# A change to a kernel

A Trainium2 kernel in raw Bass for eight cores. Each change is traced through the code before it is run; then its result is given, and at the end why.

## The inputs

The reference program's inputs, by name, type and shape, before any split over the cores:

~~~text
L0_attn_x: float32 [4, 4096, 1024]
L0_attn_qW: float32 [4, 256, 256]
L0_attn_qb: float32 [4, 256]
L0_attn_kW: float32 [4, 256, 256]
L0_attn_kb: float32 [4, 256]
L0_attn_vW: float32 [4, 256, 256]
L0_attn_vb: float32 [4, 256]
L0_attn_oW: float32 [4, 256, 256]
L0_attn_ob: float32 [4, 256]
L0_attn_J: float32 [1024]
L0_ffn_weight: float32 [1024, 1024]
L0_ffn_bias: float32 [1024]
L1_attn_Wq: float32 [1024, 1024]
L1_attn_bq: float32 [1024]
L1_attn_Wk: float32 [1024, 128]
L1_attn_bk: float32 [128]
L1_attn_Wv: float32 [1024, 128]
L1_attn_bv: float32 [128]
L1_attn_Wo: float32 [1024, 1024]
L1_attn_bo: float32 [1024]
L1_ffn_W_r: float32 [1024, 1024]
L1_ffn_W_k: float32 [1024, 1024]
L1_ffn_W_v: float32 [1024, 1024]
L1_ffn_mu_r: float32 [1024]
L1_ffn_mu_k: float32 [1024]
~~~

## The kernel

This version passes the check below. Parts that the changes do not touch are left out, as marked.

~~~python
import numpy as np
import ml_dtypes
import contextlib
import concourse.bass as bass
import concourse.mybir as mybir
from concourse.bass_utils import run_bass_kernel_spmd
F32 = mybir.dt.float32
BF16 = mybir.dt.bfloat16
F32R = mybir.dt.float32r
I32 = mybir.dt.int32
AF = mybir.ActivationFunctionType
ALU = mybir.AluOpType
AX = mybir.AxisListType
MAGIC = float(np.float32(1.5 * 2 ** 23))
D = 1024
SEQ = 4096
SPAN = 2176
NSL = SPAN // 128
# ... lines 19 to 26 left out
TILES = [(2048, 128), (0, 512), (512, 512), (1024, 512), (1536, 512)]
NT = len(TILES)
STEPS = [(T, c, hh, s) for T, (a, w) in enumerate(TILES) for c in range(8) for hh in (0, 1)
         for s in range(16 * w // 512)]
NST = len(STEPS)
SPP = [32 * w // 512 for a, w in TILES]
BASE = [sum(8 * SPP[t] for t in range(T)) for T in range(NT + 1)]
# ... lines 34 to 38 left out
def q_tile(i):
    return (i + 1) % NT
# ... lines 41 to 46 left out
def b_plan():
    plan = {e: {} for e in ("pe", "dve", "act", "pool", "sp")}
    def put(e, it, *what):
        plan[e].setdefault(it, []).append(what)
    def phase(T, p):
        return BASE[T] + 16 * p
    def half(at, name, T, j, nh):
        ic = 0
# ... lines 55 to 60 left out
        for nh in range(2):
# ... lines 62 to 71 left out
        for nh in range(2):
# ... lines 73 to 84 left out
    for nh in range(2):
# ... lines 86 to 94 left out
    for R in range(2, NT):
        T = R - 1
        for j in range(4):
            first(T, R, j, 2 * j)
            quantised(T, j, phase(R, 2 * j + 5) + 6, phase(R, 2 * j + 6) + 6)
            at = phase(R, 10 + 2 * j)
# ... lines 101 to 107 stand in the diff
    L = NT - 1
    B = BASE[L]
# ... lines 110 to 116 stand in the diff
    put("pool", E + 1, "wk")
    put("pool", E + 24, "w1o")
    put("pool", E + 75, "wr")
    def prep(i, at):
        for n, e in enumerate(at):
            put("pe", e, "pre", *i, n)
            put("dve" if n == 1 else "act", e + 0.5, "prev", *i, n)
    def last(j, o, z1, n1, q, z2, n2):
# ... lines 125 to 127 left out
        for nh in range(2):
# ... lines 129 to 139 left out
        for nh in range(2):
# ... lines 141 to 144 left out
        put("sp", n2, "y2", L, j)
    last(0, E + 5, E + 8.6, E + 15.2, E + 24.2, E + 42.4, E + 54)
    last(1, E + 9, E + 12.2, E + 19.2, E + 33.8, E + 55, E + 66.6)
# ... lines 148 to 161 stand in the diff
        for it in sorted(plan[e]):
            seq.setdefault(int(it) if it < whole[e] else it, []).extend(plan[e][it])
        plan[e] = seq
# ... lines 165 to 167 left out
           "r": (23.47, 22.27), "sga": (23.03, 23.46), "k": (24.52, 25.33),
           "relu": (23.46, 24.72), "sq": (27.60, 27.92), "v": (26.12, 27.78),
           "u": (28.07, 28.91)}
# ... lines 171 to 176 stand in the diff
          "pool": ("resl", "res", "r3", "mix", "sq", "z4", "r4"), "sp": ("tp", "at", "xt", "st")}
def c_plan():
    plan = {}
    for e, names in ENGINE.items():
        seq = []
        for t in range(NSL):
            for name in names:
                if name in PAIR_AT:
                    seq += [(8 * t + p + PAIR_AT[name], name, t, p) for p in range(8)]
                elif name in HALF_AT:
# ... lines 187 to 192 stand in the diff
    def __init__(self, nc, stack, known):
        self.nc, self.stack, self.known = nc, stack, known
        self.handles, self.n, self.value = {}, {}, {}
    def handle(self, sem):
        if sem not in self.handles:
            self.handles[sem] = self.stack.enter_context(self.nc.semaphore("S_" + sem))
            self.n[sem] = 0
        return self.handles[sem]
    def up(self, sem, *key, by=1):
        h = self.handle(sem)
        self.n[sem] += by
        self.value[(sem,) + key] = self.n[sem]
        return h, by
    def at(self, sem, *key):
        if self.known and (sem,) + key not in self.known:
            raise KeyError((sem,) + key)
        return self.handle(sem), self.known.get((sem,) + key, 1)
def build_program(known):
    nc = bass.Bass("TRN2", target_bir_lowering=False, dynamic_dma_scratch_size=8192)
    def din(name, shape, dt=F32):
        return nc.dram_tensor(name, shape, dt, kind="ExternalInput").ap()
# ... lines 214 to 227 left out
    MUR = din("MUR", [128, 8]); MUK = din("MUK", [128, 8])
    BANDM = din("BANDM", [128, 384], BF16)
# ... lines 230 to 235 left out
    Y2SP = nc.dram_tensor("Y2SP", [SPAN, D], BF16, kind="Internal").ap()
    YOUT = nc.dram_tensor("YOUT", [SPAN, D], F32, kind="ExternalOutput").ap()
    stack = contextlib.ExitStack()
    with (
        nc.sbuf_tensor("TY2", [128, 20000], F32) as TY2t,
        nc.sbuf_tensor("TY3", [128, 19456], F32) as TY3t,
        nc.sbuf_tensor("TE", [128, 20480], BF16) as TEt,
        nc.sbuf_tensor("TX", [128, 5120], F32) as TXt,
        nc.sbuf_tensor("BIASB", [128, 64], F32) as BIASB_t,
        nc.sbuf_tensor("SMALL", [128, 192], F32) as SMALL_t,
        nc.sbuf_tensor("IDB", [128, 128], BF16) as IDB_t,
        nc.psum_tensor("PALL", [128, 4096], F32) as PALL_t,
        stack,
        nc.Block() as block,
    ):
        C = Counts(nc, stack, known)
        up, at = C.up, C.at
        TY2 = TY2t.ap(); TY3 = TY3t.ap(); TE = TEt.ap(); TX = TXt.ap()
        BIASB = BIASB_t.ap(); SMALL = SMALL_t.ap(); PALL = PALL_t.ap(); IDB = IDB_t.ap()
        def bview(t, byte_off, cols):
            return t.bitcast(BF16)[:, byte_off // 2:byte_off // 2 + cols]
        def fview(t, byte_off, cols):
            return t.bitcast(F32)[:, byte_off // 4:byte_off // 4 + cols]
        def PB(b, a, n, dt=None):
            if dt is not None:
                return PALL.bitcast(dt)[:, 1024 * b + a: 1024 * b + a + n]
            return PALL[:, 512 * b + a: 512 * b + a + n]
# ... lines 263 to 295 left out
        WB = bview(TE, 0, 8 * D)
        def EXPS(m):
            return bview(TE, 16384, RING * 1024)[:, (m % RING) * 1024:(m % RING + 1) * 1024]
# ... lines 299 to 305 stand in the diff
        FBB = TX[:, 4096:5120]
        def ATT(T, c):
# ... lines 308 to 315 left out
        def DEN1(T, c):
            return fview(TY2, 77952 + (0 if T else c % 4 * 512), TILES[T][1])
        def XDQ(T, j):
            return bview(TE, 36864, 1024) if T == "w" and j % 2 else XD
# ... lines 320 to 326 stand in the diff
            return "tmm" if T == NT - 1 else "tdm"
        def PBANK(T, nh):
            return 4 + nh if T == NT - 1 else 7 - nh
# ... lines 330 to 332 left out
        def WFF(T):
            return WB if T < NT - 1 else FWB
        W1QB = bview(TY3, 0, 8 * D)
        W1KB = bview(TY3, 16384, D)
# ... lines 337 to 344 stand in the diff
            return TY3.bitcast(BF16)[p0:p0 + np_, 28672 + a:28672 + a + n]
        def V1(kc, n=1):
            return bview(TE, 32768 + kc * 256, n * 128)
        def Q1(c, a, n, p0=0, np_=128):
            return TY2.bitcast(BF16)[p0:p0 + np_, c * SPAN + a:c * SPAN + a + n]
# ... lines 350 to 352 left out
        WVB = bview(TY3, 0, 8 * D)
# ... lines 354 to 364 left out
        B1BB, EX, RL, DF, MF = (fview(TX, 4096 * k, D) for k in range(5))
# ... lines 366 to 369 left out
        BAND = bview(TY3, 72192, 384)
        def EDGES(hh):
            return bview(TY3, 72192 + 128 * hh, 512).rearrange("p (x c) -> p x c", c=256)[64 * hh:64 * hh + 64, :, 0:64]
        MU = fview(TY3, 72960, 16)
# ... lines 374 to 376 left out
            return SMALL[:, 32 + (t % 2) * 16 + a:32 + (t % 2) * 16 + a + n]
        UNITS = a_units()
# ... lines 379 to 395 stand in the diff
            if j:
                return (T, j - 1)
            return (T - 1, TILES[T - 1][1] // 128 - 1) if T else ("w", 7)
        @block.sync
        def _(y):
            y.dma_start(out=SMALL[:, 0:8], in_=JV).then_inc(*up("jload", by=16))
            y.dma_start(out=SMALL[:, 8:16], in_=KB4).then_inc(*up("kb4", by=16))
            y.dma_start(out=SMALL[:, 48:56], in_=KB4S).then_inc(*up("kb4s", by=16))
            y.dma_start(out=SMALL[:, 16:24], in_=QB4).then_inc(*up("qb4", by=16))
            y.wait_ge(*at("x0", 0))
            y.dma_start(out=VBST, in_=VBI.broadcast_to([128, D])).then_inc(*up("vbst", by=16))
            y.dma_start(out=OBST, in_=OBI.broadcast_to([128, D])).then_inc(*up("obst", by=16))
# ... lines 408 to 419 left out
            def q_load(g):
                T, c, hh = HEADS[g]
                a, w = TILES[T]
                for p in (0, 64):
                    y.dma_start(out=QB(g, w, p, 64), in_=QD[c, 64 * hh:64 * hh + 64, a:a + w]
                                ).then_inc(*up("ql%d" % (g % 4), g, by=16))
            y.wait_ge(*at("qst0", NT - 1))
            y.wait_ge(*at("qst1", NT - 1))
            for g in range(4):
                q_load(g)
            for dst, src_ap in ((BIASB[:, 32:40], B1Q), (BIASB[:, 40:41], B1K)):
                y.dma_start(out=dst, in_=src_ap).then_inc(*up("b1", by=16))
            y.wait_ge(*at("obd"))
            y.wait_ge(*at("aev", UIDX[("k", 7, 1)], 3))
# ... lines 434 to 439 stand in the diff
                        if k[0] >= 4:
                            y.wait_ge(*at("quant", "w", k[0] - 4))
                        y.dma_start(out=Z(k[0]), in_=FW[128 * k[0]:128 * k[0] + 128, :]
                                    ).then_inc(*up("zl%d" % (k[0] % 4), "w", k[0], by=16))
                    elif name == "t":
                        T, j = k
                        y.wait_ge(*at("quant", T, j))
                        if T == "w":
                            dst = WB.rearrange("p (c o) -> p c o", o=D)[:, :, 128 * j:128 * j + 128]
                        else:
                            dst = XDT(T, j).rearrange("p (c o) -> p c o", o=128)
# ... lines 451 to 454 left out
                        y.dma_start_transpose(dst, XDQ(T, j)).then_inc(*up("tdmw%d" % (j % 2) if T == "w" else "tdm", T, j, by=16))
                    elif name == "y2":
# ... lines 457 to 471 stand in the diff
                    T, c, hh = heads[n]
                    row = SUMD[16 * T + 2 * c + hh, 0:TILES[T][1]].unsqueeze(0)
                    y.wait_ge(*at("den", T, c, hh))
                    y.dma_start(out=row, in_=DEN1(T, c)[64 * hh:64 * hh + 1, :]
                                ).then_inc(*up("rowst%d" % hh, T, c, by=16))
                beside(n)
                if n - 2 in heads:
# ... lines 479 to 481 left out
                    y.dma_start(out=DEN1(T, c)[64 * hh:64 * hh + 64, :], in_=row.broadcast_to([64, TILES[T][1]])
                                ).then_inc(*up("spread%d" % (2 * (c % 2) + hh), T, c, by=16))
# ... lines 484 to 487 left out
                if s == HSP[T] - 1 and g + 4 < len(HEADS):
                    y.wait_ge(*at("sc", n))
                    q_load(g + 4)
# ... lines 491 to 502 stand in the diff
                    if 8 * t + p >= 9:
                        y.wait_ge(*at("pvm", (8 * t + p - 9) // 8, 0))
                        y.wait_ge(*at("pvm", (8 * t + p - 9) // 8, 1))
                    y.dma_start_transpose(PT(t, p).rearrange("p (x q) -> p x q", q=128), PX(t, p)
                                          ).then_inc(*up("ptl%d" % (p % 4), t, p, by=16))
                    continue
                if name == "at":
# ... lines 510 to 514 left out
                    y.dma_start_transpose(AT1.rearrange("p (c n) -> p c n", n=128), ATM1).then_inc(*up("ate", t, by=16))
# ... lines 516 to 528 left out
        def _(g):
            def table(dst, W_ap, sem):
                g.dma_start(out=dst, in_=W_ap).then_inc(*up(sem, by=16))
            def x_load(i):
                dst = bview(TE, 16384, 4096) if i % 2 == 0 else bview(TY3, 65536, 4096)
# ... lines 534 to 563 left out
            def weight(dst, W_ap, sem):
                g.dma_start(out=dst.rearrange("p (c n) -> p c n", c=8), in_=W_ap.rearrange("(c p) n -> p c n", p=128)
                            ).then_inc(*up(sem, by=16))
            def beside(it):
                for name, *k in BP["pool"].get(it, ()):
# ... lines 569 to 587 left out
                    elif name == "fwst":
                        g.wait_ge(*at("tdmw1", "w", 7))
                        g.wait_ge(*at("tdmw0", "w", 6))
                        g.dma_start(out=FWD, in_=WB).then_inc(*up("fwst", by=16))
                    elif name == "wld":
# ... lines 593 to 595 left out
                        if which == "o":
                            cols = slice(512 * nh[0], 512 * nh[0] + 512)
                            g.wait_ge(*at("wost"))
                            if T:
                                g.wait_ge(*at("fmm", T - 1, TILES[T - 1][1] // 128 - 1, nh[0]))
                            g.dma_start(out=WB.rearrange("p (c n) -> p c n", n=D)[:, :, cols], in_=wide[1][:, :, cols]
                                        ).then_inc(*up("wld%d" % nh[0], T, which, by=16))
                        else:
                            g.wait_ge(*(at("omm", T, TILES[T][1] // 128 - 1, nh[0]) if T < NT - 1 else at("pv", NST - 1)))
                            for n in nh or (0, 1):
                                cols = slice(512 * n, 512 * n + 512)
                                g.dma_start(out=wide[0][:, :, cols], in_=wide[2][:, :, cols]
# ... lines 608 to 614 stand in the diff
                        r0 = TILES[T][0] + 128 * j
                        g.dma_start(out=ZC(T, j), in_=XST[r0:r0 + 128, :]
                                    ).then_inc(*up("zx%d" % (j if T else 3), T, j, by=16))
                    elif name == "w1qkv":
                        g.wait_ge(*at("sc", BASE[4] + 2 * SPP[4] - 1))
                        weight(W1QB, W1Q, "w1q")
                        g.wait_ge(*at("sc", BASE[4] + 3 * SPP[4] - 1))
                        weight(W1KB, W1K, "w1k")
                        weight(W1VB, W1V, "w1v")
                        g.dma_start(out=B1VB, in_=B1V.broadcast_to([128, 128])).then_inc(*up("b1v", by=16))
                    elif name == "w1o":
                        g.wait_ge(*at("omm", NT - 1, 3, 1))
                        weight(W1OB, W1O, "w1o")
                    elif name == "wk":
                        g.wait_ge(*at("pv", NST - 1))
                        g.wait_ge(*at("xb", NT - 1, 3))
                        weight(WKB, WKT, "wk")
                    else:
                        g.wait_ge(*at("fmm", NT - 1, 3, 1))
# ... lines 634 to 649 stand in the diff
                    g.wait_ge(*at("resl%d" % (t % 2), t))
                    g.tensor_tensor(Z3(t), Z3(t), B1BB, ALU.add).then_inc(*up("res", t))
                elif name == "mix":
                    new, old = X3T(t)[:, :, 16:144], X3T(t)[:, :, 15:143]
                    d3, m3 = (f.rearrange("p (c x) -> p c x", x=128) for f in (DF, MF))
                    g.wait_ge(*at("xte%d" % (t % 2), t))
# ... lines 656 to 663 stand in the diff
                    for i, (dst, name_) in enumerate(((XR, "rmm"), (XK, "kmm"))):
                        if i:
                            g.wait_ge(*at("mix", t, 0))
# ... lines 667 to 672 left out
                        g.tensor_tensor(dst.rearrange("p (c x) -> p c x", x=128), m3, old, ALU.add
                                        ).then_inc(*up("mix", t, i))
                elif name in ("r3", "r4"):
                    col = 141 if name == "r3" else 157
# ... lines 677 to 694 left out
        def _(s):
            s.wait_ge(*at("jred"))
            s.activation(SMALL[:, 32:40], SMALL[:, 24:32], AF.Sin, accum_out=SMALL[:, 40:41]).then_inc(*up("sin"))
            for u, (kind, i, h) in enumerate(UNITS):
# ... lines 699 to 701 left out
                col = 0 if kind == "q" else 8 if i < 4 else 42
                for j in range(4):
                    oc = h + 2 * j
                    s.wait_ge(*at("amm", u, j))
                    if j == 0:
                        s.wait_ge(*at("bias"))
# ... lines 708 to 710 left out
                    s.activation(SQ(h, j, n), PB(4 * (u % 2) + j, 0, n), AF.Square,
                                 bias=BIASB[:, col + oc:col + oc + 1]).then_inc(*up("sq", u, j))
                s.wait_ge(*at("ssum", u))
# ... lines 714 to 719 stand in the diff
                        s.wait_ge(*at("tmm", T, j))
# ... lines 721 to 746 stand in the diff
                beside(m)
                s.wait_ge(*at("sc", m))
                if m >= RING:
                    s.wait_ge(*at("pv", (m - RING) | 1))
                s.activation(EXPS(m), PB(2 * (m % 3), 0, 1024), AF.Exp, scale=0.125).then_inc(*up("exp", m))
# ... lines 752 to 760 stand in the diff
                        c = 2 * p + hh
                        if hh == 0 and 8 * t + p >= 4:
                            s.wait_ge(*at("ptl%d" % (p % 4), t if p > 3 else t - 1, (p - 4) % 8))
                        op = s.activation(PX(t, p)[:, hh * 384:hh * 384 + 384], PB(2 * (p % 2) + hh, 0, 384), AF.Exp,
                                          bias=NEGM(t, c, 1), scale=1.0, accum_out=DEN(t, 8 * hh + p, 1))
                    op.then_inc(*up("ex", t, p))
# ... lines 767 to 790 left out
        def _(v):
# ... lines 792 to 834 left out
            for u, (kind, i, h) in enumerate(UNITS):
# ... lines 836 to 876 left out
                col = 0 if kind == "q" else 8 if i < 4 else 42
# ... lines 878 to 891 left out
                for j in range(4):
                    oc = h + 2 * j
                    dst = KB(oc, 512 * i, n) if kind == "k" else QS(h, j, n)
# ... lines 895 to 931 left out
            def add_half(name, T, j, nh, mm, base_ready):
# ... lines 933 to 935 left out
                v.tensor_tensor(zh, PB(PBANK(T, nh), 0, 512), zh, ALU.add).then_inc(*up(name, T, j, nh))
            def stats(name, T, j, base, done):
                for nh in range(2):
                    v.wait_ge(*at(name, T, j, nh))
# ... lines 940 to 945 stand in the diff
                        quant(T, j, 0 if name == "qa" else 1)
                    elif name == "z1":
                        add_half("z1", T, j, k[0], "omm", ("xb", T, j))
# ... lines 949 to 955 left out
                    elif name == "z2":
                        add_half("z2", T, j, k[0], "fmm", ("xf", T, j))
# ... lines 958 to 977 stand in the diff
                            v.wait_ge(*at("y2sp", *prev_chunk(T, j)))
                        v.tensor_scalar(Y2O(T, j), ZC(T, j), SMALL[:, 172:173], SMALL[:, 173:174], ALU.subtract, ALU.mult
                                        ).then_inc(*up("n2", T, j))
            def head_out(T, c, hh):
# ... lines 982 to 984 left out
                v.wait_ge(*at("pv", HEND(T, c, hh)))
                v.tensor_scalar(DEN1(T, c)[lo:lo + 1, :], PB(6 + hh, 0, w)[64:65, :], SHIFT[64:65, :], None, ALU.mult
                                ).then_inc(*up("den", T, c, hh))
                v.tensor_scalar(NUM1(T, c)[lo:lo + 64, :], PB(6 + hh, 0, w)[0:64, :], SHIFT[0:64, :], None, ALU.mult
                                ).then_inc(*up("hd", T, c, hh))
            def pair_out(T, c):
# ... lines 991 to 999 left out
                elif old >= 0:
                    v.wait_ge(*at("omm", old // 8 + 1, 3, 1))
# ... lines 1002 to 1009 left out
                    pair_out(*pairs[n])
                beside(n)
# ... lines 1012 to 1021 stand in the diff
                    if t >= 2 and p == 0:
                        v.wait_ge(*at("ex", t - 2, 7))
                    v.tensor_reduce(NEGM(t, 2 * p, 2), s_, AX.X, ALU.max, negate=True).then_inc(*up("mx", t, p))
                elif name == "na":
                    nh, = k
                    if nh == NA_FIRST:
                        v.wait_ge(*at("ex", t, 7))
# ... lines 1029 to 1078 left out
        def _(t):
# ... lines 1080 to 1082 left out
            for u, (kind, i, h) in enumerate(UNITS):
# ... lines 1084 to 1096 left out
                for j in range(4):
                    if u >= 2:
                        t.wait_ge(*at("aev", u - 2, j))
                    dst = PB(4 * (u % 2) + j, 0, n)
# ... lines 1101 to 1110 left out
            bank = {4: ("exp", NST - 3), 5: ("exp", NST - 3), 6: ("aev", NU - 1, 3), 7: ("aev", NU - 1, 3)}
            def free(b):
                if bank[b]:
                    t.wait_ge(*at(*bank[b]))
# ... lines 1115 to 1129 left out
            def pv(m):
# ... lines 1131 to 1144 left out
                op.then_inc(*up("pv", m + 1))
                if last:
                    bank[6 + hh] = ("hd", T, c, hh)
            def product(name, T, j, nh, ics, lhs, weight, done):
# ... lines 1149 to 1151 left out
                for ic in range(*ics):
                    op = t.matmul(PB(b, 0, 512), lhs(ic), weight[:, ic * D + nh * 512:ic * D + nh * 512 + 512],
                                  start=(ic == 0), stop=(ic == 7))
# ... lines 1155 to 1160 stand in the diff
                        nh, *ics = part
                        if ics[0] == 0:
                            t.wait_ge(*at("wld%d" % nh, T, "o"))
# ... lines 1164 to 1167 left out
                    elif name == "t":
                        t.wait_ge(*at("quant", T, j))
                        t.wait_ge(*at("idb"))
                        free(4)
                        for c in range(8):
# ... lines 1173 to 1209 stand in the diff
                            t.wait_ge(*at("wld%d" % nh, T, "f"))
                            t.wait_ge(*at(TEV(T), T, j))
                        product("fmm", T, j, nh, ics, lambda ic: XDT(T, j)[:, 128 * ic:128 * ic + 128], WFF(T), "z2")
            t.wait_ge(*at("aev", NU - 2, 3))
            for n in range(NST + 8):
# ... lines 1215 to 1218 left out
                if n % 2 and 5 <= n < NST + 4:
                    pv(n - 5)
                beside(n)
# ... lines 1222 to 1232 stand in the diff
                free(b_)
                for ic in range(8):
                    op = t.matmul(PB(b_, 0, 512), lhs[:, 128 * ic:128 * ic + 128],
                                  weight[:, ic * D + nh * 512:ic * D + nh * 512 + 512], start=(ic == 0), stop=(ic == 7))
# ... lines 1237 to 1244 stand in the diff
                    if whole:
                        for hh in (0, 1):
                            t.matmul(PB(2 * p + hh, 0, 384), IDB, BAND, start=True, stop=False, skip_group_check=True)
# ... lines 1248 to 1262 left out
                elif name == "pv":
                    nh, = k
                    b_ = DENSE[(name, t_, nh)]
# ... lines 1266 to 1284 left out
                elif name == "k":
                    nh, = k
                    t.wait_ge(*at("mix", t_, 1))
                    t.wait_ge(*at("wk"))
                    b_ = DENSE[(name, t_, nh)]
# ... lines 1290 to 1294 left out
                    op.then_inc(*up("kmm", t_, nh))
                    bank[b_] = ("relu", t_, nh)
                else:
# ... lines 1298 to 1304 stand in the diff
def build():
    return build_program(build_program({})[1])[0]
def make_inputs(core, inp):
# ... lines 1308 to 1318 left out
    band = np.where((j >= i) & (j <= i + 255), 0.0, -1e30).astype(np.float32)
# ... lines 1320 to 1368 left out
~~~

## The check

Each version is built for the chip and then run in the instruction-level simulator with its race detector on. The run must end, and the outputs must be finite and agree with the reference within bounds. A version can fail by a data race, a semaphore race, a deadlock, NaN or inf, wrong values, a read of memory that it has not written, or a refusal by the build. The simulator fills memory that was never written with NaN and refuses most reads of bytes that still belong to an earlier tile.

## Change 1, to the kernel above

~~~diff
--- before.py
+++ after.py
@@ -101,7 +101,7 @@
             end = R == NT - 1 and j == 3
             second(T, R, j, 8 + 2 * j, phase(R, 9 + 2 * j) + 18.5, *((at + 3, at + 5, at + 6) if end else
                                                                       (at + 6, at + 9, at + 12)))
-            put("pool", at + (7 if end else 16), "xld", R, j)
+            put("pool", phase(R, 14) + 4 if end else at + 16, "xld", R, j)
         for nh in range(2):
             put("pool", phase(R, 6 + nh) + 19, "wld", T, "f", nh)
             put("pool", phase(R, 14 + nh) + 19, "wld", R, "o", nh)
@@ -110,7 +110,7 @@
     put("pool", B + 100, "w1qkv")
     put("sp", phase(L, 13) + 9, "x2", 4)
     put("sp", phase(L, 14) + 13, "x2", 0)
-    put("sp", phase(L, 15) + 9, "x2", 1)
+    put("sp", NST + 7.5, "x2", 1)
     E = NST + 8
     put("pool", E, "wld", L, "f")
     put("sp", E + 1, "x2", 2)
@@ -148,14 +148,10 @@
     last(2, E + 14, E + 16.2, E + 23.2, E + 45.4, E + 67.6, E + 70.6)
     last(3, E + 18, E + 20.2, E + 32.8, E + 58, E + 71.6, E + 76)
     prep((4, -1), [E + 0.5 * n for n in range(10)])
-    prep((0, -1), [E + e for e in (13.5, 17.5, 21.7, 23.5, 25.3, 27, 28.8, 30.6, 32.4, 38)])
-    prep((1, -1), [E + 40 + 2.1 * n for n in range(10)])
-    prep((2, -1), [E + 62.1 + 1.8 * n for n in range(10)])
-    for j in range(4):
-        e = E + 80 + 5 * j
-        put("pe", e, "yt", L, j)
-        put("act", e + 0.4, "yte", L, j)
-        prep((3, j), [e + 0.5 + 0.45 * n for n in range(10)])
+    prep((0, -1), [E + e for e in (4.6, 4.65, 4.7, 4.75, 4.8, 13.5, 17.5, 21.7, 23.5, 25.3)])
+    prep((1, -1), [E + e for e in (27, 28.8, 30.6, 32.4, 38, 40, 41.5, 43, 48, 49.5)])
+    put("sp", E + 50, "band")
+    put("sp", E + 55, "b1o")
     whole = {"pe": NST + 8, "dve": NST + 13, "act": NST, "pool": 0, "sp": NST + 8}
     for e in plan:
         seq = {}
@@ -171,6 +167,9 @@
 CHUNK_AT = {"resl": 4.14, "res": 8.97, "at": 10.43, "st3": 15.85, "r3": 17.52, "n3": 16.99,
             "xt": 17.96, "mix": 23.53, "sg1": 25.57, "sg2": 25.88, "z4": 34.31, "st4": 33.73,
             "r4": 36.52, "n4": 34.74, "st": 38.74}
+LATE_AT = {"x2": 8.2, "wv": (12.6, 16.4)}
+LATE = [(0.5 + 0.75 * n, 2, oc) for n, oc in enumerate(range(10))]
+LATE += [(9.3 + 0.8 * n, 3, oc) for n, oc in enumerate((2, 3, 4, 5, 6, 7, 8, 9, 0, 1))]
 ENGINE = {"pe": ("s", "pv", "o", "r", "k", "v"),
           "dve": ("mx", "na", "z3", "st3", "n3", "u", "st4", "n4"),
           "act": ("ex", "sga", "sg1", "sg2", "relu"),
@@ -187,6 +186,15 @@
                     seq += [(8 * t + HALF_AT[name][nh], name, t, nh) for nh in (0, 1)]
                 else:
                     seq.append((8 * t + CHUNK_AT[name], name, t))
+        for at, i, oc in LATE:
+            if e == "pe":
+                seq.append((at, "pre", i, -1, oc))
+            elif e == ("dve" if oc == 1 else "act"):
+                seq.append((at + 0.5, "prev", i, -1, oc))
+        if e == "sp":
+            seq.append((LATE_AT["x2"], "x2", 3))
+        elif e == "pool":
+            seq += [(LATE_AT["wv"][nh], "wv", nh) for nh in (0, 1)]
         plan[e] = [w[1:] for w in sorted(seq)]
     return plan
 class Counts:
@@ -299,7 +307,10 @@
         OBB = fview(TE, 28672, 1024)
         def QB(g, w, p0=0, np_=128):
             return TE[p0:p0 + np_, 16384 + g % 4 * 512:16384 + g % 4 * 512 + w]
+        LASTB = (NT - 1, TILES[-1][1] // 128 - 1)
         def ZC(T, j):
+            if (T, j) == LASTB:
+                return fview(TY3, 49152, 1024)
             return Z(3 if T == 0 else j)
         def Z(j):
             return TX[:, (j % 4) * 1024:(j % 4 + 1) * 1024]
@@ -320,7 +331,11 @@
         def XDT(T, j):
             return bview(TE, 38912, 1024) if T < NT - 1 and j % 2 else bview(TY2, 73856, 1024)
         def Y2O(T, j):
-            return bview(TE, 36864, 1024) if T < NT - 1 else bview(TY2, 51200 + 2048 * j, 1024)
+            if T < NT - 1:
+                return bview(TE, 36864, 1024)
+            return bview(TY2, (51200, 53248, 75904, 65664)[j], 1024)
+        def Y2S(T, j):
+            return ("y2last" if T == NT - 1 and j > 1 else "y2sp"), T, j
         def TEV(T):
             return "teva" if T == NT - 1 else "tdm"
         def read(T):
@@ -337,8 +352,10 @@
         W1VB = bview(TY3, 18432, D)
         XLAST = bview(TY3, 20480, D)
         B1VB = fview(TY3, 22528, 128)
+        def X2T(i):
+            return XLAST if i == 4 else bview(TX, 12288, 4096) if i == 3 else bview(TY3, 24576 + 8192 * i, 4096)
         def X2(i, ic, a, n):
-            t = bview(TY3, 24576 + 8192 * i, 4096) if i < 4 else XLAST
+            t = X2T(i)
             w = 512 if i < 4 else 128
             return t[:, ic * w + a:ic * w + a + n]
         def K1(a, n, p0=0, np_=128):
@@ -379,17 +396,15 @@
         NU = len(UNITS)
         UIDX = {u: i for i, u in enumerate(UNITS)}
         BP = b_plan()
-        PREP = [(i, -1, oc) for i in (4, 0, 1, 2) for oc in range(10)]
-        for j in range(4):
-            PREP += [(NT - 1, j, "yt")] + [(3, j, oc) for oc in range(10)]
+        PREP = [(i, -1, oc) for i in (4, 0, 1) for oc in range(10)]
         pbank = {w: n % 4 for n, w in enumerate(PREP)}
         def part_of(i, j):
             return (0, TILES[q_tile(i)][1]) if j < 0 else (128 * j, 128)
         def readout(w):
-            return ("yte",) + w[:2] if w[2] == "yt" else ("prevv" if w[2] == 1 else "prev",) + w
+            return ("prevv" if w[2] == 1 else "prev",) + w
         CP = c_plan()
-        DENSE = {w: (4, 5, 6, 7)[n % 4] for n, w in enumerate(w for w in CP["pe"] if w[0] in ("pv", "o", "r", "k", "v"))}
-        LASTB = (NT - 1, TILES[-1][1] // 128 - 1)
+        DENSE = {w: (4, 5, 6, 7)[n % 4] for n, w in enumerate(w for w in CP["pe"] if w[0] in ("pv", "o", "r", "k", "v", "pre"))}
+        pbank.update({w[1:]: b for w, b in DENSE.items() if w[0] == "pre"})
         def prev_chunk(T, j):
             if T == "w":
                 return ("w", j - 1) if j else None
@@ -434,6 +449,13 @@
             y.dma_start(out=OBB, in_=OBD.broadcast_to([128, D])).then_inc(*up("obb", by=16))
             y.wait_ge(*at("aev", NU - 1, 3))
             y.dma_start(out=FBB, in_=FB.broadcast_to([128, D])).then_inc(*up("fbb", by=16))
+            def x2_load(i):
+                a, w = TILES[q_tile(i)]
+                y.wait_ge(*at(*Y2S(q_tile(i), w // 128 - 1)))
+                if i != 3:
+                    y.wait_ge(*at("sc", BASE[4] + (4 + i if i < 4 else 3) * SPP[4] - 1))
+                y.dma_start_transpose(X2T(i).rearrange("p (c n) -> p c n", n=w), Y2SP[a:a + w, :]
+                                      ).then_inc(*up("x2_%d" % i, by=16))
             def beside(it):
                 for name, *k in BP["sp"].get(it, ()):
                     if name == "fw":
@@ -457,15 +479,17 @@
                         T, j = k
                         r0 = TILES[T][0] + 128 * j
                         y.wait_ge(*at("n2", T, j))
-                        y.dma_start(out=Y2SP[r0:r0 + 128, :], in_=Y2O(T, j)).then_inc(*up("y2sp", T, j, by=16))
+                        y.dma_start(out=Y2SP[r0:r0 + 128, :], in_=Y2O(T, j)).then_inc(*up(*Y2S(T, j), by=16))
                     elif name == "x2":
-                        i, = k
-                        a, w = TILES[q_tile(i)]
-                        y.wait_ge(*at("y2sp", q_tile(i), w // 128 - 1))
-                        y.wait_ge(*at("sc", BASE[4] + (4 + i if i < 4 else 3) * SPP[4] - 1))
-                        y.dma_start_transpose((bview(TY3, 24576 + 8192 * i, 4096) if i < 4 else XLAST
-                                               ).rearrange("p (c n) -> p c n", n=w), Y2SP[a:a + w, :]
-                                              ).then_inc(*up("x2_%d" % i, by=16))
+                        x2_load(*k)
+                    elif name == "band":
+                        y.wait_ge(*at("omm", NT - 1, 3, 1))
+                        y.dma_start(out=BAND, in_=BANDM).then_inc(*up("band", by=16))
+                        y.dma_start(out=MU[:, 0:8], in_=MUR).then_inc(*up("mu", by=16))
+                        y.dma_start(out=MU[:, 8:16], in_=MUK).then_inc(*up("mu", by=16))
+                    elif name == "b1o":
+                        y.wait_ge(*at("n2", NT - 1, 0))
+                        y.dma_start(out=B1BB, in_=B1O.broadcast_to([128, D])).then_inc(*up("b1o", by=16))
             heads = {HEND(T, c, hh) + 5: (T, c, hh) for T, c, hh in HEADS}
             for n in range(NST + 8):
                 if n in heads:
@@ -491,12 +515,11 @@
             for it in BP["sp"]:
                 if it >= NST + 8:
                     beside(it)
-            y.wait_ge(*at("y2sp", *LASTB))
-            y.dma_start(out=B1BB, in_=B1O.broadcast_to([128, D])).then_inc(*up("b1o", by=16))
-            y.dma_start(out=BAND, in_=BANDM).then_inc(*up("band", by=16))
-            y.dma_start(out=MU[:, 0:8], in_=MUR).then_inc(*up("mu", by=16))
-            y.dma_start(out=MU[:, 8:16], in_=MUK).then_inc(*up("mu", by=16))
+            y.wait_ge(*at("y2sp", NT - 1, 1))
             for name, t, *k in CP["sp"]:
+                if name == "x2":
+                    x2_load(t)
+                    continue
                 if name == "tp":
                     p, = k
                     y.wait_ge(*at("ex", t, p))
@@ -608,7 +631,9 @@
                                             ).then_inc(*up("wld%d" % n, T, which, by=16))
                     elif name == "xld":
                         T, j = k
-                        if T > 1 or T == 1 and j == 3:
+                        if (T, j) == LASTB:
+                            g.wait_ge(*at("sc", BASE[4] + 7 * SPP[4] - 1))
+                        elif T > 1 or T == 1 and j == 3:
                             g.wait_ge(*at("y2sp", T - 1, j if T > 1 else 0))
                         else:
                             g.wait_ge(*at("quant", "w", 4 + j if T else 7))
@@ -634,16 +659,21 @@
                         weight(WRB, WRT, "wr")
             for it in BP["pool"]:
                 beside(it)
-            g.wait_ge(*at("y2sp", *LASTB))
+            g.wait_ge(*at("y2sp", NT - 1, 1))
             g.wait_ge(*at("pre", *PREP[-1]))
-            weight(WVB, WVT, "wv")
             g.memset(X3T(1)[:, :, 143:144], 0.0).then_inc(*up("x3zero"))
             for name, t, *k in CP["pool"]:
-                if name == "resl":
+                if name == "wv":
+                    cols = slice(512 * t, 512 * t + 512)
+                    for oc in range(2 + 4 * t, 6 + 4 * t):
+                        g.wait_ge(*at("pre", 3, -1, oc))
+                    g.dma_start(out=WVB.rearrange("p (c n) -> p c n", n=D)[:, :, cols],
+                                in_=WVT[:, cols].rearrange("(c p) n -> p c n", p=128)).then_inc(*up("wv%d" % t, by=16))
+                elif name == "resl":
                     if t >= 2:
                         g.wait_ge(*at("n3", t - 2))
-                    else:
-                        g.wait_ge(*at("pre", *PREP[-1]))
+                    if t == 2:
+                        g.wait_ge(*at("y2last", *LASTB))
                     g.dma_start(out=Z3(t), in_=Y2SP[128 * t:128 * t + 128, :]).then_inc(*up("resl%d" % (t % 2), t, by=16))
                 elif name == "res":
                     g.wait_ge(*at("b1o"))
@@ -656,8 +686,7 @@
                     g.wait_ge(*at("xte%d" % ((t - 1) % 2), t - 1) if t else at("x3zero"))
                     g.tensor_copy(X3T(t)[:, :, 15:16], X3T(t - 1)[:, :, 143:144]).then_inc(*up("edge", t))
                     g.wait_ge(*at("edge", t))
-                    if t:
-                        g.wait_ge(*at("mix", t - 1, 1))
+                    g.wait_ge(*(at("mix", t - 1, 1) if t else at("pre", *LATE[-1][1:2], -1, LATE[-1][2])))
                     g.tensor_tensor(d3, new, old, ALU.subtract).then_inc(*up("dif", t))
                     g.wait_ge(*at("dif", t))
                     g.wait_ge(*at("mu"))
@@ -714,6 +743,19 @@
                 s.activation(SQ(h, 0, n), SQ(h, 0, n), AF.Ln, bias=BIASB[:, 62:63]).then_inc(*up("sqln", u))
                 s.wait_ge(*at("sqln", u))
                 s.activation(SQ(h, 0, n), SQ(h, 0, n), AF.Exp, scale=-0.5).then_inc(*up("rn", u))
+            def project_out(T, j, oc):
+                x, w = part_of(T, j)
+                a = TILES[q_tile(T)][0] + x
+                s.wait_ge(*at("pre", T, j, oc))
+                s.wait_ge(*at("b1"))
+                if oc == 0:
+                    dst, col = K1(128 + a, w), 40
+                else:
+                    dst, col = Q1(oc - 2, a, w), 30 + oc
+                    if (T, j, oc) == PREP[2]:
+                        s.wait_ge(*at("hd", NT - 1, 7, 1))
+                s.activation(dst, PB(pbank[(T, j, oc)], 0, w), AF.Identity, bias=BIASB[:, col:col + 1]
+                             ).then_inc(*up("prev", T, j, oc))
             def beside(it):
                 for name, T, j, *k in BP["act"].get(it, ()):
                     if name == "tev":
@@ -721,26 +763,7 @@
                         s.wait_ge(*at("fmm", *prev_chunk(T, j), 1))
                         s.activation(XDT(T, j), PB(4, 0, 1024, BF16), AF.Copy).then_inc(*up("teva", T, j))
                         continue
-                    if name == "yte":
-                        s.wait_ge(*at("yt", T, j))
-                        s.activation(bview(TY3, 24576 + 8192 * 3, 4096).rearrange("p (c n) -> p c n", n=512)
-                                     [:, :, 128 * j:128 * j + 128],
-                                     PB(pbank[(T, j, "yt")], 0, 1024, BF16).rearrange("p (c n) -> p c n", n=128),
-                                     AF.Copy).then_inc(*up("yte", T, j))
-                        continue
-                    oc, = k
-                    x, w = part_of(T, j)
-                    a = TILES[q_tile(T)][0] + x
-                    s.wait_ge(*at("pre", T, j, oc))
-                    s.wait_ge(*at("b1"))
-                    if oc == 0:
-                        dst, col = K1(128 + a, w), 40
-                    else:
-                        dst, col = Q1(oc - 2, a, w), 30 + oc
-                        if (T, j, oc) == PREP[2]:
-                            s.wait_ge(*at("hd", NT - 1, 7, 1))
-                    s.activation(dst, PB(pbank[(T, j, oc)], 0, w), AF.Identity, bias=BIASB[:, col:col + 1]
-                                 ).then_inc(*up("prev", T, j, oc))
+                    project_out(T, j, *k)
             s.wait_ge(*at("cv"))
             s.activation(BIASB[:, 59:60], BIASB[:, 63:64], AF.Exp).then_inc(*up("shift"))
             for m in range(NST):
@@ -752,9 +775,10 @@
             for it in BP["act"]:
                 if it >= NST:
                     beside(it)
-            s.wait_ge(*at("y2sp", *LASTB))
             for name, t, *k in CP["act"]:
-                if name == "ex":
+                if name == "prev":
+                    project_out(t, *k)
+                elif name == "ex":
                     p, = k
                     s.wait_ge(*at("mx", t, p))
                     for hh in (0, 1):
@@ -940,6 +964,21 @@
                     op = v.bn_stats(SMALL[:, base + 6 * nh:base + 6 * nh + 6], ZC(T, j)[:, nh * 512:nh * 512 + 512])
                 chain(op)
                 v.bn_aggr(SMALL[:, base + 12:base + 14], SMALL[:, base:base + 12]).then_inc(*up(done, T, j))
+            def values_out(T, j):
+                x, w = part_of(T, j)
+                if (T, j, 1) == PREP[1]:
+                    v.wait_ge(*at("sc", NST - 1))
+                    v.wait_ge(*at("y2sp", NT - 2, 3))
+                    v.memset(K1(0, 128), 0.0)
+                    v.memset(K1(128 + SPAN, 128), 0.0)
+                    v.memset(V1(0), 0.0)
+                    v.memset(V1(1 + NSL), 0.0).then_inc(*up("pads"))
+                    v.wait_ge(*at("b1v"))
+                v.wait_ge(*at("pre", T, j, 1))
+                v.tensor_tensor(V1(1 + 4 * T + x // 128, w // 128).rearrange("p (c d) -> p c d", d=128),
+                                PB(pbank[(T, j, 1)], 0, w).rearrange("p (c d) -> p c d", d=128),
+                                B1VB.unsqueeze(1).broadcast_to([128, w // 128, 128]), ALU.add
+                                ).then_inc(*up("prevv", T, j, 1))
             def beside(it):
                 for name, T, j, *k in BP["dve"].get(it, ()):
                     if name in ("qa", "qb"):
@@ -958,20 +997,7 @@
                     elif name == "st2":
                         stats("z2", T, j, 160, "r2v")
                     elif name == "prev":
-                        x, w = part_of(T, j)
-                        if (T, j, 1) == PREP[1]:
-                            v.wait_ge(*at("sc", NST - 1))
-                            v.wait_ge(*at("y2sp", NT - 2, 3))
-                            v.memset(K1(0, 128), 0.0)
-                            v.memset(K1(128 + SPAN, 128), 0.0)
-                            v.memset(V1(0), 0.0)
-                            v.memset(V1(1 + NSL), 0.0).then_inc(*up("pads"))
-                            v.wait_ge(*at("b1v"))
-                        v.wait_ge(*at("pre", T, j, 1))
-                        v.tensor_tensor(V1(1 + 4 * T + x // 128, w // 128).rearrange("p (c d) -> p c d", d=128),
-                                        PB(pbank[(T, j, 1)], 0, w).rearrange("p (c d) -> p c d", d=128),
-                                        B1VB.unsqueeze(1).broadcast_to([128, w // 128, 128]), ALU.add
-                                        ).then_inc(*up("prevv", T, j, 1))
+                        values_out(T, j)
                     elif name == "n2":
                         v.wait_ge(*at("r2", T, j))
                         if T < NT - 1 and prev_chunk(T, j)[0] != "w":
@@ -1012,10 +1038,11 @@
             for it in BP["dve"]:
                 if it >= NST + 13:
                     beside(it)
-            v.wait_ge(*at("y2sp", *LASTB))
             NA_FIRST = 0 if HALF_AT["na"][0] < HALF_AT["na"][1] else 1
             for name, t, *k in CP["dve"]:
-                if name == "mx":
+                if name == "prev":
+                    values_out(t, k[0])
+                elif name == "mx":
                     p, = k
                     s_ = PALL[:, 1024 * (p % 2):1024 * (p % 2) + 1024].rearrange("p (b x) -> p b x", x=512)[:, :, 0:384]
                     v.wait_ge(*at("s1", t, p))
@@ -1155,6 +1182,19 @@
                 if ics[1] == 8:
                     op.then_inc(*up(name, T, j, nh))
                     bank[b] = (done, T, j, nh)
+            def project(T, j, oc):
+                a, w = part_of(T, j)
+                dst = PB(pbank[(T, j, oc)], 0, w)
+                for x in range(0, w, 128 if oc == 1 else w):
+                    for ic in range(8):
+                        if oc == 1:
+                            op = t.matmul(dst[:, x:x + 128], X2(T, ic, a + x, 128),
+                                          W1VB[:, 128 * ic:128 * ic + 128], start=(ic == 0), stop=(ic == 7))
+                        else:
+                            lhsT = (W1KB[:, 128 * ic:128 * ic + 128] if oc == 0 else
+                                    W1QB[:, D * ic + 128 * (oc - 2):D * ic + 128 * (oc - 1)])
+                            op = t.matmul(dst, lhsT, X2(T, ic, a, w), start=(ic == 0), stop=(ic == 7))
+                op.then_inc(*up("pre", T, j, oc))
             def beside(it):
                 for name, T, j, *part in BP["pe"].get(it, ()):
                     if name == "o":
@@ -1173,37 +1213,18 @@
                             op = t.transpose(PB(4, c * 128, 128, BF16), XD[:, c * 128:c * 128 + 128], IDB)
                         op.then_inc(*up("tmm", T, j))
                         bank[4] = (TEV(T), T, j)
-                    elif name == "yt":
-                        n = PREP.index((T, j, "yt"))
-                        t.wait_ge(*at("n2", T, j))
-                        t.wait_ge(*at(*readout(PREP[n - 4])))
-                        for c in range(8):
-                            op = t.transpose(PB(pbank[PREP[n]], c * 128, 128, BF16), Y2O(T, j)[:, c * 128:c * 128 + 128],
-                                             IDB)
-                        op.then_inc(*up("yt", T, j))
                     elif name == "pre":
                         oc, = part
                         n = PREP.index((T, j, oc))
                         if oc == 0:
-                            t.wait_ge(*(at("x2_%d" % T) if j < 0 else at("yte", NT - 1, j)))
+                            t.wait_ge(*at("x2_%d" % T))
                         if n < 3:
                             t.wait_ge(*at(("w1k", "w1v", "w1q")[oc]))
                         if n >= 4:
                             t.wait_ge(*at(*readout(PREP[n - 4])))
                         elif n == 0:
                             t.wait_ge(*at("exp", NST - 1))
-                        a, w = part_of(T, j)
-                        dst = PB(pbank[PREP[n]], 0, w)
-                        for x in range(0, w, 128 if oc == 1 else w):
-                            for ic in range(8):
-                                if oc == 1:
-                                    op = t.matmul(dst[:, x:x + 128], X2(T, ic, a + x, 128),
-                                                  W1VB[:, 128 * ic:128 * ic + 128], start=(ic == 0), stop=(ic == 7))
-                                else:
-                                    lhsT = (W1KB[:, 128 * ic:128 * ic + 128] if oc == 0 else
-                                            W1QB[:, D * ic + 128 * (oc - 2):D * ic + 128 * (oc - 1)])
-                                    op = t.matmul(dst, lhsT, X2(T, ic, a, w), start=(ic == 0), stop=(ic == 7))
-                        op.then_inc(*up("pre", T, j, oc))
+                        project(T, j, oc)
                     else:
                         nh, *ics = part
                         if ics[0] == 0:
@@ -1222,11 +1243,10 @@
             for it in BP["pe"]:
                 if it >= NST + 8:
                     beside(it)
-            t.wait_ge(*at("y2sp", *LASTB))
             t.wait_ge(*at("band"))
             t.wait_ge(*at("pads"))
-            t.wait_ge(*at("prev", 3, 3, 9))
-            t.wait_ge(*at("prevv", 3, 3, 1))
+            t.wait_ge(*at("prev", *PREP[-1]))
+            t.wait_ge(*at("prevv", 1, -1, 1))
             bank[6] = ("hd", NT - 1, 7, 0)
             bank[7] = ("hd", NT - 1, 7, 1)
             def square(b_, name, t_, nh, lhs, weight, done):
@@ -1237,8 +1257,19 @@
                 op.then_inc(*up(name, t_, nh))
                 bank[b_] = done
             for name, t_, *k in CP["pe"]:
-                if name == "s":
+                if name == "pre":
+                    b_ = DENSE[(name, t_, *k)]
+                    free(b_)
+                    t.wait_ge(*at("x2_%d" % t_))
+                    project(t_, *k)
+                    bank[b_] = readout((t_, *k))
+                elif name == "s":
                     p, = k
+                    if (t_, p) == (6, 0):
+                        for i in (2, 3):
+                            t.wait_ge(*at("prev", i, -1, 9))
+                            t.wait_ge(*at("prev", i, -1, 0))
+                            t.wait_ge(*at("prevv", i, -1, 1))
                     if 8 * t_ + p >= 2:
                         t.wait_ge(*at("ex", t_ if p > 1 else t_ - 1, (p - 2) % 8))
                     whole = t_ == 0 and p < 2
@@ -1298,7 +1329,7 @@
                     nh, = k
                     t.wait_ge(*at("sq2", t_, 0))
                     t.wait_ge(*at("sq2", t_, 1))
-                    t.wait_ge(*at("wv"))
+                    t.wait_ge(*at("wv%d" % nh))
                     square(DENSE[(name, t_, nh)], "vmm", t_, nh, KA, WVB, ("u", t_, nh))
         values = C.value
     return nc, values
~~~

### Trace

1. Hunks in order.
 - b_plan: `xld` of (4,3) moves to phase(4,14)+4; `x2` 1 moves to NST+7.5; the `yt`/`yte`/late `prep` entries go; `band` and `b1o` become SP items.
 - LATE adds tiles 2 and 3 of `pre`/`prev` to c_plan, with `x2` 3 and two `wv` halves.
 - ZC(4,3) goes to TY3 byte 49152, Y2O(4,2) and Y2O(4,3) to TY2 75904 and 65664, X2T(3) to TX 12288; a semaphore `y2last` appears.
 - PREP shrinks to 30 entries; DENSE includes `pre`.
 - SP: x2_load, new waits. Pool: new gate on `xld`, split `wv`, changed waits of `resl` and `dif`. ACT, DVE, PE: project_out, values_out, project; waits on `y2sp` LASTB removed.

2. ZC(4,3) occupies TY3 49152..53248. Does it land on live keys? The neighbouring gates free 8192 bytes per head pair: W1QB (0..16384) waits for 2 pairs, W1KB (16384) for 3, X2T(0) (24576) for 4. Byte 49152 is thus the seventh block, and `at("sc", BASE[4] + 7 * SPP[4] - 1)` with SPP[4]=32 is step BASE+223, the last of pair 6. X2T(2) ends at 49152 and K1 starts at 57344. The load is planned at BASE+228, after that step. `zx3` serves (3,3) before (4,3); the zx wait is left out, though (3,3) belongs to much earlier phases.

3. X2T(3) covers TX 12288..20480, that is Z(3), FBB and later DF, MF. `x2_load(3)` waits only `y2last` (4,3). The store behind it waited `n2` (4,3) on DVE; by then Z(3) of (3,3) has been consumed and FBB's last use, before z2 (4,3), is past. On the other side DF is written by `dif`, which for t=0 now waits `pre` (3,-1,1), the last LATE entry, and PE finishes matmuls in order. MF follows `dif`. Both sides are ordered.

4. Does `y2last` or `y2sp` mix DMA increments? `y2last` gets 16 each from (4,2) and (4,3); both waiters ask for 32, the total. As the Trainium skill says of DMA semaphores, only the full count proves landing, and here it is full. `y2sp` now ends at (4,1), so waits on (4,1) are also the total. The wait for (3,3) in x2_load(2) at E+1 precedes the (4,0) store on the same SP queue.

5. B1BB is TX 0..4096, which is ZC(4,0). `b1o` waits `n2` (4,0), its last reader. SP order: `band` E+50, `y2` 0 E+54, `b1o` E+55, later stores 66.6 to 76; no wait points backwards. `mu` is two DMAs, the key ends at 32. BAND at TY3 72192 waits `omm` (4,3,1); the tenant before it is in lines left out.

6. PREP: indices 0..9 tile 4, 10..19 tile 0, 20..29 tile 1. Tile 0 starts at E+4.6, after E+4.5. Index 14 at E+4.8 waits readout 10, an ACT item at E+5.1. Could that cycle? ACT items before it are tile-4 readouts, whose matmuls are issued by E+4.5. No cycle. Index 11's readout on DVE at E+5.15 precedes z1 at E+8.6. Index 20 needs `x2_1`, issued on SP at NST+7.

7. LATE banks. DENSE cycles 4..7; `free(b_)` waits the former tenant and `bank[b_] = readout(...)` names `prev` or `prevv`. Keys match: plan entries ("pre", i, -1, oc) and pbank (i, -1, oc). Twenty entries are a multiple of four, so bank assignment after them is as before. PE's `s` uses banks 0..3; the BP occupants 26..29 are closed by `prev` (1,-1,9), and `prevv` (1,-1,1) closes the DVE one.

8. Deadlock through order? Tile 2 `pre` at 0.5..7.25 have readouts 0.5 later; tile 3 at 9.3..16.5 needs `x2_3`, SP time 8.2, which waits only BP work. `wv0` at 12.6 needs oc 5 at 11.7; `wv1` at 16.4 needs oc 9 at 14.9; `dif` at 23.5 needs 16.5. Bank reuse after a dense `pv` or `o` is about 2 units later; exact HALF_AT values for those are left out, but `st3` 15.85 follows `z3`. The new entries' own dependencies run forward in time.

9. WVB lies on W1QB, both chunk-major with D columns. Columns 0..511 belong to oc 2..5, 512..1023 to oc 6..9; the loop waits `pre` 3 for exactly `range(2 + 4*t, 6 + 4*t)`, and tile 2 reads earlier on PE. `vmm` waits `wv%d` of its half.

10. Readiness of Q1, K1, V1. Slice t reads tokens up to 128t+255. For t=5 that is 895, inside tiles 0 and 1 (0..1023). At t=6, p=0 PE waits prev oc 9 and 0 and prevv for tiles 2 and 3; t=7 would be the first to need token 1024. ACT's tile-3 order ends with oc 0, covered by its own wait.

11. Removed waits on LASTB. Could C writes hit Y2O while its store reads? DVE's `na` depends on `tp` transposes, which SP issues after `y2sp` (4,1); (4,2) and (4,3) moved to 75904 and 65664. ACT's `ex` writes PX without any such wait, and PX's address is left out. XDT (73856..75904) abuts 75904, with no overlap, and DEN1 starts at 77952. `resl` t=2 waits `y2last`, and row 1536 is read only at t=12. EX and RL (Z(1), Z(2)) are written after `rmm`, hence after `n3` on DVE, behind `n2` (4,3).

12. Z3 for t=0,1 loses its explicit wait on PREP[-1], yet the pool has just waited for it before the memset. Rows 0..255 are tile 1, stored long before.

13. The riskiest new access is the transpose into X2T(3) over FBB and DF/MF; `y2last` and the `pre` wait before `dif` close it. What remains is address overlap of PX and the moved Y2O in unseen lines. No printed line produces a fault, so the forecast is that the run ends with correct outputs.

Verdict before the run: it passes the check (chance of passing: 72 in 100).

### Result

The version failed with a semaphore race.

~~~text
SemaphoreRace: PE (I-20037) waits for semaphore $177 S_wld0 >= 144, which can be met by Pool (I-1820) (incremented it to 144) and also by Pool (I-1847) (incremented it to 160): on hardware the wait may pass after either.
~~~

## Trying a fix

S_wld0 gains 16 per half-matrix load, "o" and "f" in turn over five tiles. So 144 is the ninth, (4,"o",0), and 160 the tenth, (4,"f",0). PE asks for 144 before tile 4's "o" product, planned at E+5. The "f" load, planned at E, waits for `at("pv", NST - 1)`, which precedes that PE wait and says nothing of the "o" load's landing. Both loads can be in flight, so increments of the tenth may help to reach 144. Before the change, Pool's `xld` (4,3), with its `y2sp` (3,3) wait, stood between the two loads; moving it to `phase(R, 14) + 4` and regating it likely removed the separation. Pool must see each "o" half landed before loading "f". S_wld1 has the same gap. Earlier tiles are ordered through `omm`. Waiting in the load loop keeps the early `xld`.

~~~diff
--- before.py
+++ after.py
@@ -627,4 +627,6 @@
                             g.wait_ge(*(at("omm", T, TILES[T][1] // 128 - 1, nh[0]) if T < NT - 1 else at("pv", NST - 1)))
                             for n in nh or (0, 1):
+                                if T == NT - 1:
+                                    g.wait_ge(*at("wld%d" % n, T, "o"))
                                 cols = slice(512 * n, 512 * n + 512)
                                 g.dma_start(out=wide[0][:, :, cols], in_=wide[2][:, :, cols]
~~~

Pool issues each tile 4 "f" half only after all 144 counts of its semaphore have landed, so 160 comes after the counted increments wherever PE's wait falls. Both "o" loads stand earlier on Pool and need only `fmm` (3,3), so the waits cannot close a cycle. No count or address changes. The remaining risk is a later fault that this message hid: the PX or Y2O overlap in left-out lines, or an ordering lost with the LASTB waits. Chance of passing: 72 in 100.

The patched version passed the check.

The run confirms that Pool's wait for 144 ends the race and that the PX and Y2O risks named in the forecast do not show in the check; the patched version was not run on a chip. It cures the fault and gives up the overlap of each tile 4 `"f"` half with the landing of the `"o"` half on the same semaphore. The forecast's "need only `fmm` (3,3)" is false: the code also has `g.wait_ge(*at("wost"))`. The blame on `xld` is marked likely.

## Why change 1 failed

The rule is that, among equal increments, one which a wait did not count must be ordered after that wait, or after the increments that it counted. It comes from how a wait for at least a count works, and the message applies it.

The lines that race also stand in the passing kernel. No printed chain puts the `"o"` load's landing before the `y2sp` (3,3) store.

A chip can be harmed (not run): the DMA page of the Trainium skill says two in-flight DMAs sharing a semaphore can fill the count early, so PE could read stale WB columns.

The trace in hindsight. Step 2 went wrong by what it left out. It followed `"xld"` of (4,3) only as a write into TY3, with "The load is planned at BASE+228, after that step", and did not ask what its old place at BASE+263 had kept apart on Pool. The old place was after `put("pool", phase(R, 14 + nh) + 19, "wld", R, "o", nh)` and before `put("pool", E, "wld", L, "f")`.

No step visited `wld0`. Step 4 applied the full-count rule to `y2last` and `y2sp` only. Counting the ten loads, and setting pv's n=NST+3 against `last(0, E + 5, ...)`, would have pointed to the race. Step 13's "No printed line produces a fault" is therefore false.

To carry over. Where two DMAs increment one semaphore and a wait counts only the first, check that a wait makes the first land before the second is issued, or that the waiter has passed by then. Check it again when a change moves or regates any instruction that waits between the two.
